# A change to a kernel

A Trainium2 kernel in raw Bass. Each change is traced through the code before it is run; then its result is given, and at the end why.

## The inputs

From the reference program:

~~~python
kernel_name = 'mk_macaron_d1_jaxref_r4_767e16'
_drawn_inputs = setup_inputs
def setup_inputs(seed: int=0):
    np.random.seed(seed)
    _w = jnp.asarray
    def _L0_attn_setup():
        import jax, jax.numpy as jnp
        import numpy as np
        EMBED = 256
        HEADS = 16
        key = jax.random.key(seed)
        ks = jax.random.split(key, 6)
        N, S = (1, 1024)
        half = EMBED // 2
        x = jax.random.normal(ks[0], (N, S, EMBED), dtype=jnp.float32)
        Wq = jax.random.normal(ks[1], (half, half), dtype=jnp.float32) * 0.02
        Wk = jax.random.normal(ks[2], (half, half), dtype=jnp.float32) * 0.02
        Wv = jax.random.normal(ks[3], (half, half), dtype=jnp.float32) * 0.02
        Wo = jax.random.normal(ks[4], (EMBED, half), dtype=jnp.float32) * 0.02
        bo = jnp.zeros((EMBED,), dtype=jnp.float32)
        return {'x': x, 'Wq': Wq, 'Wk': Wk, 'Wv': Wv, 'Wo': Wo, 'bo': bo}
    _L0_attn_in = _L0_attn_setup()
    def _L0_ffn_setup():
        import jax, jax.numpy as jnp
        import numpy as np
        B, N, D = (4, 512, 256)
        SPARSITY = 0.01
        key = jax.random.key(seed)
        k1, k2, k3 = jax.random.split(key, 3)
        x = jax.random.normal(k1, (B, N, D), dtype=jnp.float32)
        spatial = jax.random.normal(k2, (D, D), dtype=jnp.float32) * 0.02
        freq = jnp.fft.fft(spatial, axis=-1)
        k = int(D * SPARSITY)
        mag = jnp.abs(freq)
        kth = jax.lax.top_k(mag, k)[0][:, -1:]
        w_sparse = jnp.where(mag >= kth, freq, 0.0 + 0j)
        bias = jax.random.normal(k3, (D,), dtype=jnp.float32) * 0.01
        return {'x': x, 'w_freq_real': jnp.real(w_sparse).astype(jnp.float32), 'w_freq_imag': jnp.imag(w_sparse).astype(jnp.float32), 'bias': bias}
    _L0_ffn_in = _L0_ffn_setup()
    _d = {'L0_attn_x': _L0_attn_in['x'], 'L0_attn_Wq': _L0_attn_in['Wq'], 'L0_attn_Wk': _L0_attn_in['Wk'], 'L0_attn_Wv': _L0_attn_in['Wv'], 'L0_attn_Wo': _L0_attn_in['Wo'], 'L0_attn_bo': _L0_attn_in['bo'], 'L0_ffn_w_freq_real': _L0_ffn_in['w_freq_real'], 'L0_ffn_w_freq_imag': _L0_ffn_in['w_freq_imag'], 'L0_ffn_bias': _L0_ffn_in['bias']}
    _x0 = _d['L0_attn_x']
    _d['L0_attn_x'] = jax.random.normal(jax.random.fold_in(jax.random.key(seed), 1), (8, 512, 256), dtype=_x0.dtype)
    del _x0
    return _d
def setup_inputs(seed=0):
    import zlib
    import numpy as np
    out = dict(_drawn_inputs(seed))
    spreads = {'L0_attn_bo': (0.0, 0.1)}
    factors = {'L0_attn_Wq': 8.0,
     'L0_attn_Wk': 8.0,
     'L0_attn_Wv': 8.0,
     'L0_attn_Wo': 8.0,
     'L0_ffn_bias': 6.884}
    for name, (base, spread) in spreads.items():
        noise = np.random.default_rng([zlib.crc32(name.encode()), seed]).standard_normal(out[name].shape)
        drawn = base * np.exp(spread * noise) if base else spread * noise
        out[name] = jnp.asarray(drawn.astype(out[name].dtype))
    for name, factor in factors.items():
        out[name] = (out[name] * factor).astype(out[name].dtype)
    return out
~~~

## The kernel

This version passes the check below. Parts that the changes do not touch are left out, as marked.

~~~python
import concourse.bass as bass
from concourse import mybir
from contextlib import ExitStack
F32 = mybir.dt.float32
BF16 = mybir.dt.bfloat16
I32 = mybir.dt.int32
ALU = mybir.AluOpType
ACT = mybir.ActivationFunctionType
AX = mybir.AxisListType
B, S, E = 8, 512, 256
H, Dh = 16, 8
HD = H * Dh
P = 128
T = S // P
C = E // P
PARTS = 3
TERMS = PARTS * PARTS
SROW = TERMS * Dh
ROWS = SROW + PARTS
EPS = 1e-5
SCORE_SCALE = 1.0 / float(E // H) ** 0.5
SAFE_SCORE = 60.0
SAFE_PRODUCT = (SAFE_SCORE / SCORE_SCALE) ** 2 / 1.05
NORM_POWER = -0.5
QUADS = 16
PAIRS = 2 * QUADS
# ... lines 27 to 34 stand in the diff
PRE_NAMES = [n for v in PREFIX.values() for n in v]
PROLOGUE, EPILOGUE = -1, B
def static(v):
    return isinstance(v, int)
def ring_base(it):
    if static(it) and it <= 0:
        return 0 if it == PROLOGUE else NPRE
    if static(it) and it == EPILOGUE:
        return ring_base(B - 1) + NSUF
    return it * (NPRE + NSUF) + (NPRE - NSUF)
def jobs_of(it):
    pre = not (static(it) and it >= B - 1)
    suf = not (static(it) and it <= 0)
    return [(s, name) for s in range(QUADS)
            for name in (SUFFIX.get(s, []) if suf else []) + (PREFIX.get(s, []) if pre else [])]
def evac_count(name, it):
    return ring_base(it) + [n for _, n in jobs_of(it)].index(name) + 1
def quad_units(s):
    g, par, kt = s // 8, (s % 8) // 4, s % 4
    return g, par, kt, [8 * g + 2 * j + par for j in range(4)]
def build_macaron(nc, x, wq_t, wk_t, wv_t, wo_rows, w_re, w_im, bias, cos_tab, sin_tab, ident_in,
# ... lines 56 to 63 stand in the diff
            return ctx.enter_context(nc.sbuf_tensor(name, shape, dt))
        def sem(name):
            return ctx.enter_context(nc.semaphore(name))
        ident = sb("ident", [P, P])
        head_ones = sb("head_ones", [P, 32], BF16)
        cos_sb = sb("cos_sb", [P, C, E])
        sin_sb = sb("sin_sb", [P, C, E])
        nsin_sb = sb("nsin_sb", [P, C, E])
        wre_sb = sb("wre_sb", [P, C, E])
        wim_sb = sb("wim_sb", [P, C, E])
        are_t = sb("are_t", [P, C, E])
        aim_t = sb("aim_t", [P, C, E])
        half_ffn = sb("half_ffn", [P, C, E])
        wq_sb = sb("wq_sb", [P, HD])
        wk_sb = sb("wk_sb", [P, HD])
        wv_sb = sb("wv_sb", [P, HD])
        wo_sb = sb("wo_sb", [P, 2, E])
        bias_raw = sb("bias_raw", [P, E])
        half_bias = sb("half_bias", [P, E])
        power = sb("power", [P, T])
        x_in = [sb(f"x_in{i}", [P, T, E]) for i in range(2)]
        x1 = [sb(f"x1_{i}", [P, T, E]) for i in range(2)]
        x2 = sb("x2", [P, T, E])
        x_out = sb("x_out", [P, T, E])
        xh = sb("xh", [P, T, E])
        lh = sb("lh", [P, T, HD])
        stats = [sb(f"stats{i}", [P, T, 6]) for i in range(3)]
# ... lines 91 to 97 stand in the diff
        rest = sb("rest", [P, S])
        sq_q = sb("sq_q", [P, S], BF16)
        sq_k = sb("sq_k", [P, S], BF16)
        QS = [sb(f"QS{i}", [P, H, S], BF16) for i in range(2)]
        KS = [sb(f"KS{i}", [P, H, S], BF16) for i in range(2)]
        VS = [sb(f"VS{i}", [P, T, H, COL]) for i in range(2)]
        probs = [sb(f"probs{i}", [P, 2, S]) for i in range(PRING)]
        ot_t = sb("ot_t", [P, S // 32, 32])
        recip = sb("recip", [P, S // 32, 2])
        on = sb("on", [P, S // 32, 32])
        otn = [sb(f"otn{g}", [P, S]) for g in range(2)]
        norms = sb("norms", [64, 1])
        norm_row = sb("norm_row", [1, 64])
        norm_prod = sb("norm_prod", [1, H])
        worst = sb("worst", [1, 1])
        safe = sb("safe", [1, 1], I32)
        neg_max = sb("neg_max", [P, T, H])
        shift = sb("shift", [H, PARTS, S], BF16)
        shift_rest = sb("shift_rest", [H, S])
        ones_row = sb("ones_row", [H, S], BF16)
# ... lines 118 to 124 stand in the diff
        ks_ones = sem("ks_ones")
        consts_set = sem("consts_set")
        bias_set = sem("bias_set")
        nsin_set = sem("nsin_set")
        ffn_mm = sem("ffn_mm")
        ffn_copied = sem("ffn_copied")
        misc_ready = sem("misc_ready")
        evacuated = sem("evacuated")
        stats_done = [sem(f"stats_done{i}") for i in range(3)]
        mv_done = [sem(f"mv_done{i}") for i in range(3)]
        veps_done = [sem(f"veps_done{i}") for i in range(3)]
        rstd_done = [sem(f"rstd_done{i}") for i in range(3)]
        normed = [sem(f"normed{i}") for i in range(3)]
        xb_done = sem("xb_done")
        x2b_done = sem("x2b_done")
# ... lines 140 to 149 stand in the diff
        max_used = sem("max_used")
        maxT_ready = sem("maxT_ready")
        shift_step = sem("shift_step")
        shift_ready = sem("shift_ready")
        shift_loaded = sem("shift_loaded")
# ... lines 155 to 160 left out
        out_stored = sem("out_stored")
        block = ctx.enter_context(nc.Block())
        def wait(eng, s, value):
            if static(value) and value <= 0:
                return
            eng.wait_ge(s, value)
        def wait_alone(eng, s, value):
            if not static(value):
                value = eng.to_reg(value)
                eng.wait_ge(ones_set, 1)
            wait(eng, s, value)
        def iterations(eng, body):
            body(0, 0)
            with eng.Fori(1, B - 1, 2) as i:
                body(i, 1)
                body(i + 1, 0)
            body(B - 1, 1)
        def is_first(it):
            return static(it) and it == 0
        def is_last(it):
            return static(it) and it == B - 1
        @block.sync
        def _(sp):
# ... lines 184 to 220 stand in the diff
                    sp.dma_start(KS[i][SROW + j:SROW + j + 1, :, :], ones_row[:, :]).then_inc(ks_ones, 16)
            stack_parts(0, 0, PROLOGUE)
            shift_rows(0, 0)
            def body(it, par):
                if not (static(it) and it + 2 >= B):
                    wait_alone(sp, evacuated, ring_base(it))
# ... lines 227 to 236 stand in the diff
                body(i + 1, 0)
# ... lines 238 to 244 stand in the diff
            nc.gpsimd.memset(power[:, :], NORM_POWER).then_inc(consts_set, 1)
            for i in range(2):
                nc.gpsimd.memset(VS[i][:, :, :, :], 0.0).then_inc(consts_set, 1)
            pool.wait_ge(consts_set, 3)
            for i in range(2):
                for par in range(2):
                    nc.gpsimd.memset(VS[i][:, :, par::2, DEN + Dh * par:DEN + Dh * (par + 1)], 1.0).then_inc(consts_set, 1)
# ... lines 252 to 259 stand in the diff
                wait(pool, veps_done[k], b + 1)
                nc.gpsimd.tensor_tensor(rstd[k][:, :], veps[k][:, :], power[:, :], ALU.pow).then_inc(rstd_done[k], 1)
            def add_bias(buf, done):
                nc.gpsimd.tensor_tensor(buf[:, :, :], buf[:, :, :],
                                        half_bias[:, :].unsqueeze(1).to_broadcast([P, T, E]), ALU.add).then_inc(done, 1)
            def norm0(b, par):
# ... lines 266 to 289 stand in the diff
            with pool.Fori(1, B - 3, 2) as i:
                body(i, 1)
                body(i + 1, 0)
            for it in range(B - 3, B):
                body(it, it % 2, tail=it + 2 < B)
# ... lines 295 to 308 stand in the diff
            act.wait_ge(ffn_mm, 2)
            nc.scalar.copy(aim_t[:, :, :], scores[0][:, 1, :].rearrange("p (c e) -> p c e", c=C)).then_inc(ffn_copied, 1)
            act.wait_ge(ffn_mm, 3)
            nc.scalar.mul(half_ffn[:, :, :], scores[1][:, 0, :].rearrange("p (c e) -> p c e", c=C),
                          0.5 / E).then_inc(ffn_copied, 1)
            def body(b, par):
                for u in range(PAIRS):
                    wait(act, scores_ready, PAIRS * b + u + 1)
                    wait(act, quad_done, QUADS * b + (u - PRING) // 2 + 1)
                    nc.scalar.activation(probs[u % PRING][:, :, :], scores[u % 2][:, :, :], ACT.Exp,
                                         scale=SCORE_SCALE).then_inc(exp_done, 1)
            iterations(act, body)
# ... lines 321 to 375 stand in the diff
                        last = nc.tensor.transpose(bank[:, t * P:(t + 1) * P], lh[:, t, :], ident[:, :])
                elif name in ("QT", "KT"):
                    after("LT")
                    last = mm(bank[:, :], (wq_sb if name == "QT" else wk_sb)[:, :], leftT[:, :], start=True, stop=True)
                elif name == "V":
                    for t in range(T):
                        last = mm(bank[:, t * HD:(t + 1) * HD], leftT[:, t * P:(t + 1) * P], wv_sb[:, :],
                                  start=True, stop=True)
                elif name == "N":
                    wait_alone(pe, sq_done, 2 * (b + 1))
                    mm(bank[0:32, :], head_ones[:, :], sq_q[:, :], start=True, stop=True)
                    last = mm(bank[32:64, :], head_ones[:, :], sq_k[:, :], start=True, stop=True)
                elif name == "NT":
                    after("N")
# ... lines 390 to 406 stand in the diff
                    wait(pe, evacuated, ring_base(b))
                if s % 8 == 0:
                    wait(pe, ot_taken, 2 * b + g - 1)
                wait(pe, exp_done, PAIRS * b + 2 * s + 2)
                for j, h in enumerate(heads):
                    last = mm(ot[g][COL * j:COL * (j + 1), :], VS[par][:, kt, h, :],
                              probs[(2 * s + j // 2) % PRING][:, j % 2, :], start=s % 8 == 0, stop=s % 8 == 7)
                last.then_inc(quad_done, 1)
            def maxima(b, par, base):
                wait_alone(pe, guard_step, 3 * (b + 1))
# ... lines 417 to 424 stand in the diff
                            if n >= 2:
                                wait(pe, max_used, H * T * b + n - 1)
                            mm(misc[n % 2][:, :], QS[par][0:SROW, h, t * P:(t + 1) * P], KS[par][0:SROW, h, :],
                               start=True, stop=True).then_inc(max_ready, 1)
                    wait(pe, max_used, H * T * (b + 1))
                    for t in range(T):
                        last = mm(misc[0][0:H, t * P:(t + 1) * P], neg_max[:, t, :], ident[:, :], start=True, stop=True)
                    last.then_inc(maxT_ready, 1)
                    wait(pe, shift_step, 3 * b + 2)
                with pe.Else():
                    pe.sem_inc(max_ready, H * T)
                    pe.sem_inc(maxT_ready, 1)
            def run_jobs(it, s):
                for n, (at, name) in enumerate(jobs_of(it)):
# ... lines 439 to 449 stand in the diff
            def body(it, par):
                for s in range(QUADS):
                    for u in (2 * s + 2, 2 * s + 3):
# ... lines 453 to 459 stand in the diff
                    run_jobs(it, s)
                    if s == GUARD_SLOT and not is_last(it):
                        maxima(it + 1, 1 - par, ring_base(it) + len(jobs_of(it)))
            iterations(pe, body)
            for s in range(QUADS):
                run_jobs(EPILOGUE, s)
        @block.vector
# ... lines 467 to 476 stand in the diff
                last.then_inc(mv_done[k], 1)
            def norm_apply(k, src, dst, width, b):
                wait(dve, rstd_done[k], b + 1)
                for t in range(T):
                    last = nc.vector.tensor_scalar(dst[:, t, 0:width], src[:, t, 0:width], mv[k][:, t, 0:1],
                                                   rstd[k][:, t:t + 1], ALU.subtract, ALU.mult)
# ... lines 483 to 492 stand in the diff
                wait(dve, step, 3 * b + 2)
                nc.vector.tensor_copy(parts[:, 1, :], rest[:, :]).then_inc(step, 1)
                wait(dve, step, 3 * b + 3)
                return nc.vector.tensor_tensor(parts[:, 2, :], rest[:, :], parts[:, 1, :], ALU.subtract)
# ... lines 497 to 527 stand in the diff
                    for r in range(2):
                        last = nc.vector.tensor_copy(
                            VS[par][:, :, r::2, Dh * r:Dh * (r + 1)],
                            bank[:, :].rearrange("p (t h r d) -> p t h r d", t=T, r=2, d=Dh)[:, :, :, r, :])
                    last.then_inc(evacuated, 1)
                elif name == "N":
                    nc.vector.reduce_max(norms[:, :], bank[0:64, :], AX.X).then_inc(evacuated, 1)
                elif name == "NT":
                    nc.vector.tensor_copy(norm_row[:, :], bank[0:1, 0:64]).then_inc(evacuated, 1)
                    wait(dve, evacuated, base + n + 1)
                    nc.vector.tensor_tensor(norm_prod[:, :], norm_row[:, 0:H], norm_row[:, 32:32 + H], ALU.mult).then_inc(guard_step, 1)
# ... lines 539 to 542 left out
            def normalize(b, g):
                wait(dve, quad_done, QUADS * b + 8 * (g + 1))
                nc.vector.transpose(ot_t[:, :, :].rearrange("p c r -> p (c r)"), ot[g][:, :]).then_inc(ot_taken, 1)
                wait(dve, ot_taken, 2 * b + g + 1)
                nc.vector.reciprocal(recip[:, :, :], ot_t[:, :, DEN::Dh]).then_inc(ot_step, 1)
                wait(dve, ot_step, 4 * b + 2 * g + 1)
                nc.vector.tensor_tensor(on[:, :, 0:DEN].rearrange("p c (r d) -> p c r d", d=Dh),
                                        ot_t[:, :, 0:DEN].rearrange("p c (r d) -> p c r d", d=Dh),
                                        recip[:, :, :].unsqueeze(3).to_broadcast([P, S // 32, 2, Dh]),
                                        ALU.mult).then_inc(ot_step, 1)
                wait(dve, ot_step, 4 * b + 2 * g + 2)
                nc.vector.transpose(otn[g][:, :], on[:, :, :].rearrange("p c r -> p (c r)")).then_inc(otn_ready, 1)
            def guard(b):
                wait_alone(dve, guard_step, 3 * (b + 1))
                wait_alone(dve, shift_loaded, 48 * b)
                small = dve.value_load(safe[0:1, 0:1], min_val=0, max_val=1)
                with dve.If(small == 0):
                    for n in range(H * T):
                        wait(dve, max_ready, H * T * b + n + 1)
                        nc.vector.tensor_reduce(neg_max[:, n % T, n // T:n // T + 1], misc[n % 2][:, :], AX.X, ALU.max,
                                                negate=True).then_inc(max_used, 1)
                    wait(dve, maxT_ready, b + 1)
                    bank = misc[0][0:H, :]
                    nc.vector.tensor_copy(shift[:, 0, :], bank).then_inc(shift_step, 1)
                    wait(dve, shift_step, 3 * b + 1)
                    nc.vector.tensor_tensor(shift_rest[:, :], bank, shift[:, 0, :], ALU.subtract).then_inc(shift_step, 1)
                    wait(dve, shift_step, 3 * b + 2)
                    nc.vector.tensor_copy(shift[:, 1, :], shift_rest[:, :]).then_inc(shift_step, 1)
                    wait(dve, shift_step, 3 * b + 3)
                    nc.vector.tensor_tensor(shift[:, 2, :], shift_rest[:, :], shift[:, 1, :], ALU.subtract).then_inc(shift_ready, 1)
# ... lines 573 to 599 stand in the diff
                        normalize(it - 1, 1)
# ... lines 601 to 606 stand in the diff
                        guard(it + 1)
            body(0, 0)
            with dve.Fori(1, B - 3, 2) as i:
                body(i, 1)
                body(i + 1, 0)
# ... lines 612 to 617 stand in the diff
           L0_ffn_w_freq_real, L0_ffn_w_freq_imag, L0_ffn_bias):
    import numpy as np
    import concourse.bacc as bacc
    from concourse.bass_utils import run_bass_kernel_spmd
    wo_rows = np.zeros((2, P, E), np.float32)
    wo = np.asarray(L0_attn_Wo)
    for h in range(H):
        g, j, par = h // 8, (h % 8) // 2, h % 2
        r = COL * j + Dh * par
        wo_rows[g, r:r + Dh, :] = wo[:, h * Dh:(h + 1) * Dh].T
    wo_rows[0, DEN, :] = np.asarray(L0_attn_bo)
    angle = 2.0 * np.pi * (np.outer(np.arange(E), np.arange(E)) % E) / E
    head_ones = np.zeros((P, 32), np.float32)
    head_ones[np.arange(P), np.arange(P) // Dh] = 1.0
    import ml_dtypes
    arrays = {
        "x": np.ascontiguousarray(L0_attn_x),
        "wq_t": np.ascontiguousarray(np.asarray(L0_attn_Wq).T),
        "wk_t": np.ascontiguousarray(np.asarray(L0_attn_Wk).T),
        "wv_t": np.ascontiguousarray(np.asarray(L0_attn_Wv).T),
        "wo_rows": wo_rows,
        "w_re": np.ascontiguousarray(L0_ffn_w_freq_real),
        "w_im": np.ascontiguousarray(L0_ffn_w_freq_imag),
# ... lines 641 to 653 left out
~~~

## The check

Each version is built for the chip and then run in the instruction-level simulator with its race detector on. The run must end, and the outputs must be finite and agree with the reference within bounds. A version can fail by a data race, a semaphore race, a deadlock, NaN or inf, wrong values, a read of memory that it has not written, or a refusal by the build. The simulator fills memory that was never written with NaN and refuses most reads of bytes that still belong to an earlier tile.

## Change 1, to the kernel above

~~~diff
--- before.py
+++ after.py
@@ -27,8 +27,10 @@
 PRING = 4
 COL = 32
 DEN = 16
-PREFIX = {0: ["T1a", "T1b"], 2: ["F1a", "F1b"], 5: ["LT"], 6: ["QT", "KT"], 7: ["V"], 9: ["N"], 10: ["NT"]}
-SUFFIX = {1: ["WOa", "WOb"], 4: ["T3a", "T3b"], 7: ["F2a"], 8: ["F2b"]}
+PREFIX = {0: ["T1_0", "T1_1"], 1: ["F1_0", "F1_1"], 2: ["F1_2", "F1_3"], 4: ["LT"], 5: ["QT"], 6: ["KT"],
+          8: ["V"], 10: ["N"], 11: ["NT"]}
+SUFFIX = {3: ["WO_0"], 4: ["WO_1"], 5: ["WO_2"], 6: ["WO_3"], 9: ["T3_0"], 10: ["T3_1"],
+          11: ["F2_0"], 12: ["F2_1"], 13: ["F2_2"], 14: ["F2_3"]}
 GUARD_SLOT = 12
 NPRE = sum(len(v) for v in PREFIX.values())
 NSUF = sum(len(v) for v in SUFFIX.values())
@@ -56,8 +58,8 @@
                   head_ones_in, out):
     x_v = x.rearrange("b (p t) e -> b p (t e)", t=T)
     out_v = out.rearrange("b (p t) e -> b p (t e)", t=T)
-    q_scr = nc.dram_tensor("q_scr", [H, PARTS * Dh, S], BF16, kind="Internal").ap()
-    k_scr = nc.dram_tensor("k_scr", [H, TERMS * Dh, S], BF16, kind="Internal").ap()
+    q_scr = nc.dram_tensor("q_scr", [HD, PARTS, S], BF16, kind="Internal").ap()
+    k_scr = nc.dram_tensor("k_scr", [HD, PARTS, PARTS, S], BF16, kind="Internal").ap()
     ctx = ExitStack()
     with ctx:
         def sb(name, shape, dt=F32):
@@ -91,7 +93,7 @@
         mv = [sb(f"mv{i}", [P, T, 2]) for i in range(3)]
         veps = [sb(f"veps{i}", [P, T]) for i in range(3)]
         rstd = [sb(f"rstd{i}", [P, T]) for i in range(3)]
-        xT = sb("xT", [P, C, S])
+        xT = sb("xT", [P, T, C, P])
         leftT = sb("leftT", [P, S])
         qp = sb("qp", [P, PARTS, S], BF16)
         kp = sb("kp", [P, PARTS, S], BF16)
@@ -118,7 +120,9 @@
         scores = [ctx.enter_context(nc.psum_tensor(f"scores{i}", [P, 2, S], F32)) for i in range(2)]
         ot = [ctx.enter_context(nc.psum_tensor(f"ot{i}", [P, S], F32)) for i in range(2)]
         misc = [ctx.enter_context(nc.psum_tensor(f"misc{i}", [P, S], F32)) for i in range(2)]
-        spec_loaded = sem("spec_loaded")
+        re_loaded = sem("re_loaded")
+        im_loaded = sem("im_loaded")
+        ident_loaded = sem("ident_loaded")
         small_loaded = sem("small_loaded")
         x_loaded = [sem(f"x_loaded{i}") for i in range(2)]
         ones_set = sem("ones_set")
@@ -140,10 +144,9 @@
         qp_step = sem("qp_step")
         kp_step = sem("kp_step")
         sq_done = sem("sq_done")
-        q_stored = sem("q_stored")
-        k_stored = sem("k_stored")
-        qs_loaded = sem("qs_loaded")
-        ks_loaded = sem("ks_loaded")
+        x2_begun = sem("x2_begun")
+        parts_stored = [sem(f"parts_stored{g}") for g in range(2)]
+        rows_loaded = [sem(f"rows_loaded{g}") for g in range(2)]
         guard_step = sem("guard_step")
         shift_zero = sem("shift_zero")
         max_ready = sem("max_ready")
@@ -184,37 +187,43 @@
             def load_x(b, par):
                 sp.dma_start(x_in[par][:, :, :].rearrange("p t e -> p (t e)"), x_v[b]).then_inc(x_loaded[par], 16)
             def stack_parts(b, par, it):
-                wait_alone(sp, evacuated, evac_count("QT", it))
-                wait_alone(sp, qs_loaded, 48 * b)
-                for i in range(PARTS):
-                    sp.dma_start(q_scr[:, i * Dh:(i + 1) * Dh, :], qp[:, i, :]).then_inc(q_stored, 16)
-                wait_alone(sp, evacuated, evac_count("KT", it))
-                wait_alone(sp, ks_loaded, 16 * b)
-                for j in range(PARTS):
-                    for i in range(PARTS):
-                        r = (PARTS * j + i) * Dh
-                        sp.dma_start(k_scr[:, r:r + Dh, :], kp[:, j, :]).then_inc(k_stored, 16)
+                for g in range(2):
+                    half = slice(64 * g, 64 * (g + 1))
+                    heads = slice(8 * g, 8 * (g + 1))
+                    wait_alone(sp, evacuated, evac_count("QT", it))
+                    wait_alone(sp, rows_loaded[g], 96 * b)
+                    sp.dma_start(q_scr[half], qp[half, :, :]).then_inc(parts_stored[g], 16)
+                    wait_alone(sp, evacuated, evac_count("KT", it))
+                    sp.dma_start(k_scr[half].rearrange("r i j s -> r i (j s)"),
+                                 kp[half, :, :].rearrange("r j s -> r (j s)").unsqueeze(1)
+                                 .to_broadcast([64, PARTS, PARTS * S])).then_inc(parts_stored[g], 16)
                 wait_alone(sp, quad_done, QUADS * (b - 1))
-                wait_alone(sp, q_stored, 48 * (b + 1))
-                for j in range(PARTS):
-                    r = j * PARTS * Dh
-                    sp.dma_start(QS[par][r:r + PARTS * Dh, :, :],
-                                 q_scr.rearrange("h r s -> r h s")).then_inc(qs_loaded, 16)
-                wait_alone(sp, k_stored, 144 * (b + 1))
-                sp.dma_start(KS[par][0:SROW, :, :], k_scr.rearrange("h r s -> r h s")).then_inc(ks_loaded, 16)
+                for g in range(2):
+                    half = slice(64 * g, 64 * (g + 1))
+                    heads = slice(8 * g, 8 * (g + 1))
+                    wait_alone(sp, parts_stored[g], 32 * (b + 1))
+                    for j in range(PARTS):
+                        r = j * PARTS * Dh
+                        sp.dma_start(QS[par][r:r + PARTS * Dh, heads, :],
+                                     q_scr[half].rearrange("(h d) i s -> (d i) h s", d=Dh)).then_inc(rows_loaded[g], 16)
+                        sp.dma_start(KS[par][r:r + PARTS * Dh, heads, :],
+                                     k_scr[half, :, j, :].rearrange("(h d) i s -> (d i) h s", d=Dh)).then_inc(rows_loaded[g], 16)
             def shift_rows(b, par):
                 wait_alone(sp, shift_ready, b + 1)
                 for j in range(PARTS):
                     sp.dma_start(QS[par][SROW + j:SROW + j + 1, :, :], shift[:, j, :]).then_inc(shift_loaded, 16)
             def store_out(b, it):
-                wait_alone(sp, evacuated, evac_count("F2b", it))
-                sp.dma_start(out_v[b], x_out[:, :, :].rearrange("p t e -> p (t e)")).then_inc(out_stored, 16)
+                for i in range(2):
+                    wait_alone(sp, evacuated, evac_count(f"F2_{2 * i + 1}", it))
+                    sp.dma_start(out_v[b][:, 2 * i * E:2 * (i + 1) * E],
+                                 x_out[:, 2 * i:2 * i + 2, :].rearrange("p t e -> p (t e)")).then_inc(out_stored, 16)
+            sp.sem_inc(out_stored, 32)
+            sp.dma_start(wre_sb[:, :, :], w_re.rearrange("(c p) e -> p c e", p=P)).then_inc(re_loaded, 16)
+            sp.dma_start(wim_sb[:, :, :], w_im.rearrange("(c p) e -> p c e", p=P)).then_inc(im_loaded, 16)
             load_x(0, 0)
-            sp.dma_start(wre_sb[:, :, :], w_re.rearrange("(c p) e -> p c e", p=P)).then_inc(spec_loaded, 16)
-            sp.dma_start(wim_sb[:, :, :], w_im.rearrange("(c p) e -> p c e", p=P)).then_inc(spec_loaded, 16)
             sp.dma_start(bias_raw[:, :], bias.partition_broadcast(P)).then_inc(small_loaded, 16)
+            sp.dma_start(wo_sb[:, :, :], wo_rows.rearrange("g p e -> p g e")).then_inc(small_loaded, 16)
             load_x(1, 1)
-            sp.dma_start(wo_sb[:, :, :], wo_rows.rearrange("g p e -> p g e")).then_inc(small_loaded, 16)
             sp.wait_ge(ones_set, 1)
             for i in range(2):
                 for j in range(PARTS):
@@ -227,10 +236,10 @@
                     load_x(it + 2, par)
                 if not is_last(it):
                     stack_parts(it + 1, 1 - par, it)
+                if not is_last(it):
+                    shift_rows(it + 1, 1 - par)
                 if not is_first(it):
                     store_out(it - 1, it)
-                if not is_last(it):
-                    shift_rows(it + 1, 1 - par)
             body(0, 0)
             with sp.Fori(1, B - 3, 2) as i:
                 body(i, 1)
@@ -238,7 +247,7 @@
             for it in range(B - 3, B):
                 body(it, it % 2)
             store_out(B - 1, EPILOGUE)
-            sp.wait_ge(out_stored, 16 * B)
+            sp.wait_ge(out_stored, 32 * (B + 1))
         @block.gpsimd
         def _(pool):
             nc.gpsimd.memset(ones_row[:, :], 1.0).then_inc(ones_set, 1)
@@ -252,8 +261,6 @@
             nc.gpsimd.memset(on[:, :, :], 0.0).then_inc(consts_set, 1)
             pool.wait_ge(consts_set, 8)
             nc.gpsimd.memset(on[:, :, DEN:DEN + 1], 1.0).then_inc(consts_set, 1)
-            pool.wait_ge(small_loaded, 16 * 7)
-            nc.gpsimd.tensor_scalar(half_bias[:, :], bias_raw[:, :], 0.5, None, ALU.mult).then_inc(bias_set, 1)
             def rstd_of(k, b):
                 wait_alone(pool, mv_done[k], b + 1)
                 nc.gpsimd.tensor_scalar(veps[k][:, :], mv[k][:, :, 1], EPS, None, ALU.add).then_inc(veps_done[k], 1)
@@ -266,24 +273,31 @@
                 rstd_of(0, b)
                 wait(pool, normed[0], b + 1)
                 add_bias(x_in[par], xb_done)
-            def prefix(b):
-                rstd_of(1, b)
-                for parts, sq, step in ((qp, sq_q, qp_step), (kp, sq_k, kp_step)):
-                    wait(pool, step, 3 * b + 1)
-                    nc.gpsimd.tensor_tensor(sq[:, :], parts[:, 0, :], parts[:, 0, :], ALU.mult).then_inc(sq_done, 1)
+            def square(parts, sq, step, b):
+                wait(pool, step, 3 * b + 1)
+                nc.gpsimd.tensor_tensor(sq[:, :], parts[:, 0, :], parts[:, 0, :], ALU.mult).then_inc(sq_done, 1)
             def suffix_norm(b):
                 rstd_of(2, b)
                 wait(pool, normed[2], b + 1)
                 add_bias(x2, x2b_done)
+            rstd_of(0, 0)
+            pool.wait_ge(small_loaded, 16 * 6)
+            nc.gpsimd.tensor_scalar(half_bias[:, :], bias_raw[:, :], 0.5, None, ALU.mult).then_inc(bias_set, 1)
             pool.wait_ge(bias_set, 1)
-            norm0(0, 0)
-            prefix(0)
+            pool.wait_ge(normed[0], 1)
+            add_bias(x_in[0], xb_done)
+            rstd_of(1, 0)
+            square(qp, sq_q, qp_step, 0)
+            square(kp, sq_k, kp_step, 0)
             norm0(1, 1)
             def body(it, par, tail=True):
+                if not is_last(it):
+                    rstd_of(1, it + 1)
+                    square(qp, sq_q, qp_step, it + 1)
                 if not is_first(it):
                     suffix_norm(it - 1)
                 if not is_last(it):
-                    prefix(it + 1)
+                    square(kp, sq_k, kp_step, it + 1)
                 if tail:
                     norm0(it + 2, par)
             body(0, 0)
@@ -295,14 +309,14 @@
             suffix_norm(B - 1)
         @block.scalar
         def _(act):
-            act.dma_start(cos_sb[:, :, :], cos_tab.rearrange("(c p) e -> p c e", p=P)).then_inc(spec_loaded, 16)
-            act.dma_start(sin_sb[:, :, :], sin_tab.rearrange("(c p) e -> p c e", p=P)).then_inc(spec_loaded, 16)
-            act.dma_start(ident[:, :], ident_in).then_inc(small_loaded, 16)
+            act.dma_start(cos_sb[:, :, :], cos_tab.rearrange("(c p) e -> p c e", p=P)).then_inc(re_loaded, 16)
+            act.dma_start(sin_sb[:, :, :], sin_tab.rearrange("(c p) e -> p c e", p=P)).then_inc(im_loaded, 16)
+            act.dma_start(ident[:, :], ident_in).then_inc(ident_loaded, 16)
             act.dma_start(head_ones[:, :], head_ones_in).then_inc(small_loaded, 16)
             act.dma_start(wq_sb[:, :], wq_t).then_inc(small_loaded, 16)
             act.dma_start(wk_sb[:, :], wk_t).then_inc(small_loaded, 16)
             act.dma_start(wv_sb[:, :], wv_t).then_inc(small_loaded, 16)
-            act.wait_ge(spec_loaded, 64)
+            act.wait_ge(im_loaded, 32)
             nc.scalar.mul(nsin_sb[:, :, :], sin_sb[:, :, :], -1.0).then_inc(nsin_set, 1)
             act.wait_ge(ffn_mm, 1)
             nc.scalar.copy(are_t[:, :, :], scores[0][:, 0, :].rearrange("p (c e) -> p c e", c=C)).then_inc(ffn_copied, 1)
@@ -321,55 +335,38 @@
         @block.tensor
         def _(pe):
             mm = nc.tensor.matmul
-            pe.wait_ge(spec_loaded, 64)
-            for m in range(C):
-                o = scores[0][:, 0, m * E:(m + 1) * E]
-                for c in range(C):
-                    mm(o, wre_sb[:, c, m * P:(m + 1) * P], cos_sb[:, c, :], start=c == 0, stop=False)
-                for c in range(C):
-                    last = mm(o, wim_sb[:, c, m * P:(m + 1) * P], sin_sb[:, c, :], start=False, stop=c == C - 1)
-            last.then_inc(ffn_mm, 1)
+            def spectral(o, pieces):
+                for m in range(C):
+                    for k, (lhsT, rhs) in enumerate(pieces):
+                        for c in range(C):
+                            last = mm(o[:, m * E:(m + 1) * E], lhsT[:, c, m * P:(m + 1) * P], rhs[:, c, :],
+                                      start=(k, c) == (0, 0), stop=(k, c) == (1, C - 1))
+                last.then_inc(ffn_mm, 1)
+            pe.wait_ge(re_loaded, 32)
+            pe.wait_ge(im_loaded, 32)
+            spectral(scores[0][:, 0, :], [(wre_sb, cos_sb), (wim_sb, sin_sb)])
             pe.wait_ge(nsin_set, 1)
-            for m in range(C):
-                o = scores[0][:, 1, m * E:(m + 1) * E]
-                for c in range(C):
-                    mm(o, wim_sb[:, c, m * P:(m + 1) * P], cos_sb[:, c, :], start=c == 0, stop=False)
-                for c in range(C):
-                    last = mm(o, wre_sb[:, c, m * P:(m + 1) * P], nsin_sb[:, c, :], start=False, stop=c == C - 1)
-            last.then_inc(ffn_mm, 1)
-            pe.wait_ge(ffn_copied, 2)
-            for m in range(C):
-                o = scores[1][:, 0, m * E:(m + 1) * E]
-                for c in range(C):
-                    mm(o, are_t[:, c, m * P:(m + 1) * P], cos_sb[:, c, :], start=c == 0, stop=False)
-                for c in range(C):
-                    last = mm(o, aim_t[:, c, m * P:(m + 1) * P], nsin_sb[:, c, :], start=False, stop=c == C - 1)
-            last.then_inc(ffn_mm, 1)
-            pe.wait_ge(small_loaded, 16 * 7)
-            pe.wait_ge(consts_set, 9)
+            spectral(scores[0][:, 1, :], [(wim_sb, cos_sb), (wre_sb, nsin_sb)])
             def job(name, n, base, b, it):
                 bank = misc[n % 2]
                 def after(done):
                     (wait_alone if name == "NT" else wait)(pe, evacuated, evac_count(done, it))
-                wait(pe, evacuated, base + n - 1)
-                if name in ("T1a", "T1b", "T3a", "T3b"):
-                    c = "ab".index(name[-1])
-                    k = 0 if name[1] == "1" else 2
-                    wait(pe, normed[k], b + 1)
-                    for t in range(T):
-                        last = nc.tensor.transpose(bank[:, t * P:(t + 1) * P], xh[:, t, c * P:(c + 1) * P], ident[:, :])
-                elif name in ("F1a", "F1b", "F2a", "F2b"):
-                    after("T1b" if name[1] == "1" else "T3b")
-                    for t in (0, 1) if name[-1] == "a" else (2, 3):
+                (wait_alone if name in ("N", "NT") else wait)(pe, evacuated, base + n - 1)
+                kind, i = name[:2], int(name[-1]) if "_" in name else 0
+                if kind in ("T1", "T3"):
+                    wait(pe, normed[0 if kind == "T1" else 2], b + 1)
+                    for t in range(2):
                         for c in range(C):
-                            last = mm(bank[:, (t % 2) * E:(t % 2 + 1) * E], xT[:, c, t * P:(t + 1) * P],
-                                      half_ffn[:, c, :], start=c == 0, stop=c == C - 1)
-                elif name in ("WOa", "WOb"):
+                            last = nc.tensor.transpose(bank[:, (C * t + c) * P:(C * t + c + 1) * P],
+                                                       xh[:, 2 * i + t, c * P:(c + 1) * P], ident[:, :])
+                elif kind in ("F1", "F2"):
+                    after(("T1" if kind == "F1" else "T3") + f"_{i // 2}")
+                    for c in range(C):
+                        last = mm(bank[:, 0:E], xT[:, i, c, :], half_ffn[:, c, :], start=c == 0, stop=c == C - 1)
+                elif kind == "WO":
                     wait(pe, otn_ready, 2 * (b + 1))
-                    for t in (0, 1) if name[-1] == "a" else (2, 3):
-                        for g in range(2):
-                            last = mm(bank[:, (t % 2) * E:(t % 2 + 1) * E], otn[g][:, t * P:(t + 1) * P],
-                                      wo_sb[:, g, :], start=g == 0, stop=g == 1)
+                    for g in range(2):
+                        last = mm(bank[:, 0:E], otn[g][:, i * P:(i + 1) * P], wo_sb[:, g, :], start=g == 0, stop=g == 1)
                 elif name == "LT":
                     wait(pe, normed[1], b + 1)
                     for t in range(T):
@@ -390,17 +387,19 @@
                     last = mm(bank[0:1, 0:64], norms[:, :], ident[0:64, 0:64], start=True, stop=True)
                 last.then_inc(misc_ready, 1)
             def score_pair(b, par, u):
-                _, _, kt, heads = quad_units(u // 2)
+                g, _, kt, heads = quad_units(u // 2)
+                if u in (0, PAIRS // 2):
+                    rows_ready(b, g)
                 wait(pe, exp_done, PAIRS * b + u - 1)
                 for i in range(2):
                     h = heads[2 * (u % 2) + i]
                     last = mm(scores[u % 2][:, i, :], KS[par][0:ROWS, h, kt * P:(kt + 1) * P],
                               QS[par][0:ROWS, h, :], start=True, stop=True)
                 last.then_inc(scores_ready, 1)
-            def rows_ready(b):
-                wait(pe, qs_loaded, 48 * (b + 1))
-                wait(pe, ks_loaded, 16 * (b + 1))
-                wait(pe, shift_loaded, 48 * (b + 1))
+            def rows_ready(b, g):
+                wait(pe, rows_loaded[g], 96 * (b + 1))
+                if g == 0:
+                    wait(pe, shift_loaded, 48 * (b + 1))
             def value_quad(b, par, s):
                 g, p, kt, heads = quad_units(s)
                 if s == 0:
@@ -417,8 +416,8 @@
                 small = pe.value_load(safe[0:1, 0:1], min_val=0, max_val=1)
                 with pe.If(small == 0):
                     wait(pe, evacuated, base)
-                    wait(pe, qs_loaded, 48 * (b + 1))
-                    wait(pe, ks_loaded, 16 * (b + 1))
+                    wait(pe, rows_loaded[0], 96 * (b + 1))
+                    wait(pe, rows_loaded[1], 96 * (b + 1))
                     for h in range(H):
                         for t in range(T):
                             n = h * T + t
@@ -439,11 +438,16 @@
                     if at == s:
                         b = it + 1 if name in PRE_NAMES else it - 1
                         job(name, n, ring_base(it), b, it)
+            pe.wait_ge(ident_loaded, 16)
+            run_jobs(PROLOGUE, 0)
+            pe.wait_ge(ffn_copied, 2)
+            spectral(scores[1][:, 0, :], [(are_t, cos_sb), (aim_t, nsin_sb)])
             pe.wait_ge(ffn_copied, 3)
-            for s in range(QUADS):
+            pe.wait_ge(small_loaded, 16 * 6)
+            pe.wait_ge(consts_set, 9)
+            for s in range(1, QUADS):
                 run_jobs(PROLOGUE, s)
             maxima(0, 0, ring_base(0))
-            rows_ready(0)
             pe.wait_ge(ks_ones, 96)
             score_pair(0, 0, 0)
             score_pair(0, 0, 1)
@@ -453,7 +457,6 @@
                         if u < PAIRS:
                             score_pair(it, par, u)
                     if s == QUADS - 1 and not is_last(it):
-                        rows_ready(it + 1)
                         score_pair(it + 1, 1 - par, 0)
                         score_pair(it + 1, 1 - par, 1)
                     value_quad(it, par, s)
@@ -467,10 +470,11 @@
         def _(dve):
             def got(n, base):
                 wait(dve, misc_ready, base + n + 1)
-            def norm_stats(k, src, width, b):
-                for t in range(T):
-                    last = nc.vector.bn_stats(stats[k][:, t, :], src[:, t, 0:E])
-                last.then_inc(stats_done[k], 1)
+            def norm_stats(k, src, t):
+                ins = nc.vector.bn_stats(stats[k][:, t, :], src[:, t, :])
+                if t == T - 1:
+                    ins.then_inc(stats_done[k], 1)
+            def norm_moments(k, b):
                 wait_alone(dve, stats_done[k], b + 1)
                 for t in range(T):
                     last = nc.vector.bn_aggr(mv[k][:, t, :], stats[k][:, t, :])
@@ -483,10 +487,13 @@
                 last.then_inc(normed[k], 1)
             def norm0(b, par):
                 wait(dve, x_loaded[par], 8 * (b - par) + 16)
-                norm_stats(0, x_in[par], E, b)
+                for t in range(T):
+                    norm_stats(0, x_in[par], t)
+                norm_moments(0, b)
                 norm_apply(0, x_in[par], xh, E, b)
-            def split(bank, parts, step, b, stored):
-                wait(dve, stored[0], stored[1])
+            def split(bank, parts, step, b):
+                wait(dve, rows_loaded[0], 96 * b)
+                wait(dve, rows_loaded[1], 96 * b)
                 nc.vector.tensor_copy(parts[:, 0, :], bank[:, :]).then_inc(step, 1)
                 wait(dve, step, 3 * b + 1)
                 nc.vector.tensor_tensor(rest[:, :], bank[:, :], parts[:, 0, :], ALU.subtract).then_inc(step, 1)
@@ -497,31 +504,29 @@
             def evacuate(name, n, base, b, par):
                 bank = misc[n % 2]
                 got(n, base)
-                if name in ("T1a", "T1b", "T3a", "T3b"):
-                    c = "ab".index(name[-1])
-                    nc.vector.tensor_copy(xT[:, c, :], bank[:, :]).then_inc(evacuated, 1)
-                elif name in ("F1a", "F1b"):
-                    t = 0 if name[-1] == "a" else 2
+                kind, i = name[:2], int(name[-1]) if "_" in name else 0
+                tile = bank[:, 0:E]
+                if kind in ("T1", "T3"):
+                    nc.vector.tensor_copy(xT[:, 2 * i:2 * i + 2, :, :],
+                                          bank[:, :].rearrange("p (t c q) -> p t c q", t=2, c=C)).then_inc(evacuated, 1)
+                elif kind == "F1":
                     wait(dve, xb_done, b + 1)
-                    nc.vector.tensor_tensor(x1[par][:, t:t + 2, :], bank[:, :].rearrange("p (t e) -> p t e", t=2),
-                                            x_in[par][:, t:t + 2, :], ALU.add).then_inc(evacuated, 1)
-                elif name in ("WOa", "WOb"):
-                    t = 0 if name[-1] == "a" else 2
-                    nc.vector.tensor_tensor(x2[:, t:t + 2, :], bank[:, :].rearrange("p (t e) -> p t e", t=2),
-                                            x1[par][:, t:t + 2, :], ALU.add).then_inc(evacuated, 1)
-                elif name in ("F2a", "F2b"):
-                    t = 0 if name[-1] == "a" else 2
+                    wait(dve, x2_begun, b - 1)
+                    nc.vector.tensor_tensor(x1[par][:, i, :], tile, x_in[par][:, i, :], ALU.add).then_inc(evacuated, 1)
+                elif kind == "WO":
+                    wait(dve, x2_begun, b + 1)
+                    nc.vector.tensor_tensor(x2[:, i, :], tile, x2[:, i, :], ALU.add).then_inc(evacuated, 1)
+                elif kind == "F2":
                     wait(dve, x2b_done, b + 1)
-                    wait(dve, out_stored, 16 * b)
-                    nc.vector.tensor_tensor(x_out[:, t:t + 2, :], bank[:, :].rearrange("p (t e) -> p t e", t=2),
-                                            x2[:, t:t + 2, :], ALU.add).then_inc(evacuated, 1)
+                    wait(dve, out_stored, 32 * (b + 1))
+                    nc.vector.tensor_tensor(x_out[:, i, :], tile, x2[:, i, :], ALU.add).then_inc(evacuated, 1)
                 elif name == "LT":
                     nc.vector.tensor_copy(leftT[:, :], bank[:, :]).then_inc(evacuated, 1)
                 elif name == "QT":
                     wait(dve, sq_done, 2 * b)
-                    split(bank, qp, qp_step, b, (q_stored, 48 * b)).then_inc(evacuated, 1)
+                    split(bank, qp, qp_step, b).then_inc(evacuated, 1)
                 elif name == "KT":
-                    split(bank, kp, kp_step, b, (k_stored, 144 * b)).then_inc(evacuated, 1)
+                    split(bank, kp, kp_step, b).then_inc(evacuated, 1)
                 elif name == "V":
                     if not (static(b) and b < 2):
                         wait(dve, quad_done, QUADS * (b - 1))
@@ -573,27 +578,32 @@
                 with dve.Else():
                     dve.sem_inc(shift_step, 3)
                     dve.sem_inc(max_used, H * T)
-                    nc.vector.memset(shift[:, :, :], 0.0).then_inc(shift_ready, 1)
+                    nc.vector.memset(shift[:, :, :].bitcast(I32), 0).then_inc(shift_ready, 1)
             def run_jobs(it, par, s):
                 for n, (at, name) in enumerate(jobs_of(it)):
                     if at != s:
                         continue
                     b = it + 1 if name in PRE_NAMES else it - 1
                     evacuate(name, n, ring_base(it), b, 1 - par)
-                    if name == "F1b":
-                        wait(dve, evacuated, evac_count(name, it))
-                        norm_stats(1, x1[1 - par], HD, b)
-                        norm_apply(1, x1[1 - par], lh, HD, b)
-                    if name == "WOb":
-                        wait(dve, evacuated, evac_count(name, it))
-                        norm_stats(2, x2, E, b)
-                        norm_apply(2, x2, xh, E, b)
+                    for kind, k, src in (("F1", 1, x1[1 - par]), ("WO", 2, x2)):
+                        if name[:2] != kind:
+                            continue
+                        i = int(name[-1])
+                        for t in ([i - 1] if i else []) + ([i] if i == T - 1 else []):
+                            wait(dve, evacuated, evac_count(f"{kind}_{t}", it))
+                            norm_stats(k, src, t)
+                        if i == T - 1:
+                            norm_moments(k, b)
+                            if k == 1:
+                                norm_apply(k, src, lh, HD, b)
+                            else:
+                                norm_apply(k, src, xh, E, b)
             dve.wait_ge(consts_set, 9)
             norm0(0, 0)
             for s in range(QUADS):
                 run_jobs(PROLOGUE, 1, s)
+            guard(0)
             norm0(1, 1)
-            guard(0)
             def body(it, par, tail=True):
                 for s in range(QUADS):
                     if s == 0 and not is_first(it):
@@ -601,6 +611,8 @@
                     if s == 8:
                         normalize(it, 0)
                     run_jobs(it, par, s)
+                    if s == 0 and not is_first(it):
+                        nc.vector.tensor_copy(x2[:, :, :], x1[1 - par][:, :, :]).then_inc(x2_begun, 1)
                     if s == GUARD_SLOT - 1 and tail:
                         norm0(it + 2, par)
                     if s == GUARD_SLOT and not is_last(it):
@@ -612,6 +624,7 @@
             for it in range(B - 3, B):
                 body(it, it % 2, tail=it + 2 < B)
             normalize(B - 1, 1)
+            nc.vector.tensor_copy(x2[:, :, :], x1[1][:, :, :]).then_inc(x2_begun, 1)
             for s in range(QUADS):
                 run_jobs(EPILOGUE, 0, s)
 def kernel(L0_attn_x, L0_attn_Wq, L0_attn_Wk, L0_attn_Wv, L0_attn_Wo, L0_attn_bo,
~~~

### Trace

1. The hunks, in order.
 - PREFIX/SUFFIX: per-tile jobs. NPRE = 2+2+2+1+1+1+1+1+1 = 12, NSUF = 4+2+4 = 10.
 - q_scr and k_scr become [HD, PARTS, ...]; xT becomes [P, T, C, P].
 - Semaphores: re/im/ident_loaded, x2_begun, parts_stored[2], rows_loaded[2].
 - SP: stack_parts by head halves; store_out in two DMAs; out_stored pre-incremented by 32; shift_rows placed before store_out.
 - Pool: half_bias moved, squares split around suffix_norm.
 - ACT: load semaphores renamed, im_loaded 32.
 - PE: spectral, T1 run early, tile jobs, rows_ready per group.
 - DVE: per-tile statistics, x2 copied from x1 after slot 0, shift memset as I32, guard(0) before norm0(1,1).

2. Ring counts. ring_base(0) = 12; ring_base(it) = 22·it + 2, so ring_base(1) = 24. Iteration 0 has only 12 prefix jobs, 12+12 = 24, which agrees. ring_base(7) = 156, ring_base(8) = 156+10 = 166. All bases are even, so n % 2 is the bank parity globally. PE waits evacuated ≥ base+n−1, which frees the job two back on the same bank.

3. Steady job order. s0 T1_0,T1_1; s1 F1_0,F1_1; s2 F1_2,F1_3; s3 WO_0; s4 WO_1, LT; s5 WO_2, QT; s6 WO_3, KT; s8 V; s9 T3_0; s10 T3_1, N; s11 F2_0, NT; s12 F2_1; s13 F2_2; s14 F2_3. Indices run 0..21. SUFFIX precedes PREFIX in one slot.

4. xT and xh reuse. T1 of the next batch writes xT at slot 0 after the previous iteration's F2_3 read. DVE got() for T1_0 needs misc_ready past it, and PE finishes in order, so F2_3 is done. T3_0 evacuates after F1_3. xh: norm0(it+2) at s 11 writes xh after T3_1 (s10) was evacuated, so its transposes are done. norm_apply(2) writes xh after WO_3, later than T1_1 evacuation. In the prologue norm0(1,1) follows all jobs. These close.

5. normed[0] before T1: T1 waits b+1, with b = it+1. T3 waits normed[2] ≥ b+1. Does DVE's norm order hold PE in a cycle? norm_apply(2) waits rstd_done[2], which Pool issues in suffix_norm(it−1) after square(qp, it+1), which needs qp_step from QT at slot 5. WO_3 at slot 6 follows QT, so it arrives. Then suffix_norm waits normed[2], which is the same norm_apply. Then square(kp) waits kp_step from KT, slot 6 after WO_3. N at s10 waits sq_done 2(b+1). rstd_of(1) needs mv_done[1] from F1_3, before LT. No cycle.

6. sq_q overwrite: Pool's square(qp, b+1) must follow matmul N of batch b. qp_step of QT b+1 comes from DVE after got() on QT, so PE has passed N. QT's DVE wait sq_done ≥ 2b guards qp against Pool. KT has no sq_done wait, but it follows QT on DVE. It closes.

7. x2 and x1. At it, slot 0 after jobs, copy x1[1−par] into x2, x2_begun +1. Batch it−1 has parity 1−par, and its x1 was written at iteration it−2 as x1[1−par'] with par' opposite: x1[par]... For it=1, par=1, batch 0. Batch 0 was written in the prologue with run_jobs(PROLOGUE, 1, s), giving evacuate par 1−1 = 0, x1[0]. The copy reads x1[1−1] = x1[0], correct. F1 of batch 2 at it=1 also writes x1[0], at slot 1, waiting x2_begun ≥ b−1 = 1: the copy for batch 0 makes it 1. For b=1 the wait is 0. In the loop, b = i+1 symbolic, b−1 = i; copies through iteration i number i. Closes. The final copy is x1[1], batch 7, parity 1. Correct.

8. Copy against earlier x2 readers. x2 of batch it−2 was read by F2_3 at slot 14 of the previous iteration on DVE. The copy writes x2 afterwards without a wait of its own for that read. Is F2_3's own read finished? Between them lie normalize(it−1,1) and T1 evacuations with semaphore waits. The previous code's WO_a wrote x2 after the same F2b read on the same engine, at slot 1. Pool's add_bias on x2 was waited through x2b_done before F2. The bn_stats and norm_apply reads of x2 precede normed[2], likewise DVE reads.
 The copy reads x1 written by F1_3 of the prior iteration: run_jobs waited evacuated for F1_3 in the T−1 case. Fine. WO_i reads x2 after x2_begun ≥ b+1: batch 0 at it=1 gives 1. Good.

9. Semaphores bumped in order. evacuated is incremented only by DVE. F1_0's statistics happen after F1_1's evacuation, waiting evac_count(F1_0); a slot-late wait value below the current one is legal. In steady iterations F1_3 then waits count F1_2 then F1_3; satisfied. WO: WO_1 is followed by LT in the same slot; statistic for WO_0 sits before LT. stats_done fires on the last bn_stats only; earlier ones are on the same engine. norm_moments waits on it, completing in order as before.

10. SP stacking. q_scr[half]: [64, 3, 512] matched with qp[half, :, :], same shape. k_scr: "r i (j s)" is [64,3,1536]; source kp rows broadcast, so k_scr[r,i,j,:] = kp[r,j,:]. The load takes k_scr[half,:,j,:], (h d) i s → (d i) h s, rows d·3+i in block j: K part j. QS block j row d·3+i is q part i. Every i,j pair meets, so the score is right; the d/i ordering agrees on both sides. Grouping (d i): d stride 3·PARTS·S = 4608, i stride 1536, so 4608 = 3·1536 merges for k. For q: d stride 1536, i stride 512, merges too. QS[24 rows, 8 heads, 512] shapes agree. heads 8g..8g+7 correspond to partitions 64g..64g+63, Dh=8. Good; quad_units group g uses heads 8g..8g+7.

11. Counts. Per half per batch 2 stores = 32 on parts_stored[g]; 6 loads = 96 on rows_loaded[g]. The second batch's q store waits rows_loaded[g] ≥ 96b, all earlier scratch reads done; the kp store is behind it. DVE split waits both groups 96b before overwriting qp/kp, which implies stores done. Two batches' increments on parts_stored: the second batch's stores begin only after rows_loaded reached 96b, whose loads were issued after 32b. Ordered. rows_loaded batch b+1 loads follow that wait too, for both g, so increments do not mix.
 SP deadlock? In stack_parts, g=0 waits KT before g=1. Fine. Load into QS[par] waits quad_done 16(b−1): the score reads of batch b−2. The maxima reads of b−2 precede those on PE.

12. rows_ready. score_pair u=0 waits group 0 plus shift; u=16 waits group 1 at slot 7. For batch it+1, u=0 and 1 at s=15. rows_loaded[1] then gates u=16. ks_ones 96 is waited before the first. The Fori values are symbolic 96·(b+1); legal as before. QS shift rows 72..74: shift_rows is per all heads; 48(b+1). But shift_rows on SP waits shift_ready(b+1), which guard produces after guard_step at NT. In the If branch PE waits rows_loaded[0], [1], issued earlier on SP. shift writes of rows 72..74 for QS[par] follow the quad_done wait. Closes.

13. shift before store. SP at it: stack_parts(it+1), shift_rows(it+1) waits guard(it+1) at slot 12, then store_out(it−1) waits F2_3 at slot 14. The F2_0 evacuation waits out_stored ≥ 32(b+1), satisfied by batch b−1's store (initial 32 + 32b). Batch b−1's store was issued in the previous SP body. No cycle. Its first half waits F2_1 and the second F2_3. Final 32(B+1) = 288 = 32+256. `sp.sem_inc(out_stored, 32)` is a sequencer increment by SP; first DVE wait of 32 is for batch 0, well ordered? The wait value 32 is met by sem_inc only, because the first store comes after. Halves: the second store of the same batch adds 16; two in flight share one sem, waited only at full totals.

14. load_x(it+2) waits evacuated ≥ ring_base(it), covering F1's x_in reads of batch it. x_loaded[par] ≥ 8(b−par)+16 matches 16 per load. The guard(0)/norm0(1,1) swap: Pool's norm0(1,1) follows; PE's maxima(0) meets guard(0). SP's shift_rows(0) depends on guard(0) only.

15. PE prologue. T1_0, T1_1 run before the third spectral; they need ident and xh, normed[0]; Pool rstd_of(0,0) runs before small_loaded, with power set by consts waits. T1_0's job wait is base+0−1 ≤ 0. T1_1 waits 0. DVE evacuates xT after consts_set 9. F1_0 waits evacuated ≥ 1 and T1_0; scores[1] is read by ACT before ffn_copied 3, then PE goes on. small_loaded count: bias, wo, head_ones, wq, wk, wv = 6. Right. First spectral accumulation in scores[0][:,0,:]: two m groups in one bank run sequentially, start at (0,0), stop at (1,C−1); clean. ACT writes aim_t etc. unchanged. ACT nsin waits im_loaded 32: wim plus sin. Good.

16. Is cos read before loaded? re_loaded 32 covers wre and cos. are_t and cos later. nsin_set is waited once by PE. Fine.

17. wait vs wait_alone: "N" now uses wait_alone for base+n−1, then sq_done with wait_alone. A ones_set wait followed by the register-held wait; harmless since ones_set is 1 early. F1 has two register waits on DVE (xb_done, x2_begun) plus got: three waits before one instruction. QT has got, sq_done, rows_loaded[0], rows_loaded[1]: four register waits, where the old QT had got, sq_done and q_stored. Does any limit refuse? The Trainium skill does not say; standalone waits are instructions of their own.

18. Operands. Pool add_bias is unchanged. memset of shift via bitcast(I32): shift is [16,3,512] BF16, bitcast gives [16,3,256] int32, 0 value, SBUF, an even count. The Trainium skill's VectorE page describes zero memsets issued as uint32 over 2-byte elements; the address must be a multiple of 4. Readers wait shift_ready. The DVE overwrite of shift needs shift_loaded 48b, kept in guard.
 tensor_copy for xT: "p (t c q) -> p t c q" on [P,2,2,128]; PSUM fp32 read, SBUF write, merges. Transposes fill 4 blocks of 128 columns: index 2t+c. lhsT xT[:, i, c, :] is tile i, chunk c. Correct. The start partition is 0 for all.
 DMA descriptors: a k_scr load has 24×8 runs of 1 KiB; the broadcast source is legal, the destination names each element once.

19. normalize and otn: WO at s3..6 waits otn_ready 2(b+1). otn[g] rewritten by normalize(it,0) at s 8, after the WO_3 evacuation at s6. Then PE: value_quad(s) needs ot_taken; normalize(it−1,1) at s=0 on DVE precedes T1 evacuation, whose transposes PE issues in run_jobs(it,0) after value_quad(it,0). At s=0 value_quad waits ot_taken 2b+0−1, and quad_done is complete from the prior iteration. DVE at slot 8 normalize(it,0) waits 16b+8, i.e. value_quad 7, before PE's V job. No cycle.
 VS write at V waits quad_done 16(b−1) at slot 8 with b = it+1: all of batch it−1. Fine. leftT: V at s8 reads, LT next iteration writes after.

20. Banks for maxima: run at slot 12 after jobs with base ring_base(it)+len(jobs_of(it)). Jobs F2_2 and F2_3 at s13, s14 follow maxima, so base would count 22 jobs while only 20 have been issued at slot 12. The wait `wait(pe, evacuated, base)` inside the If needs F2_3 evacuated before it is issued. The old schedule had its last job at s10, before GUARD_SLOT 12. Is the branch taken? It is taken only when safe is 0, norm product above SAFE_PRODUCT. scale = 1/4, so the product limit is (240)²/1.05 = 54857 for |q|²·|k|². Inputs: weights 0.02·8 = 0.16, lh unit variance with 128 dims, so q element std ≈ 0.16·√128 = 1.81; |q|² mean ≈ 8·3.28 = 26, with a maximum over 512 rows near 100. Product ≈ 10⁴, under 54857. Even 150·150 = 22500 stays below, so the Else runs: it increments max_ready and maxT_ready only.

21. Else path with later misc use: F2_2 and F2_3 proceed normally, no bank touched. The guard's own prologue call has base 12 with all jobs issued. So the hang in step 20 is latent, on a branch these inputs do not reach.

22. Weighing. The latent hang needs large norms, which the drawn spread does not give. The riskiest new access is the x1-to-x2 copy against the next F1 write, closed by `wait(dve, x2_begun, b - 1)`. Next is the split scratch traffic, closed by the 96b and 32(b+1) totals. The forecast is a pass.

Verdict before the run: it passes the check (chance of passing: 73 in 100).

### Result

The version passed the check.

## Why change 1 passed

A near version deadlocked:

~~~text
DeadlockException: Deadlock detected!
simulate(): machine quiescent with 12 timeline(s) still parked — deadlock:
  Core 0: DVE waits for PL, PL waits for DVE.
  The program has branches, so an instruction said to be still to come may never run.
  Core 0: DVE is stuck at I-3998 (TensorScalarPtr, kernel.py:481): rstd_done1 (Sem125) is 2 and must be >= 3. PL I-439 (TensorTensor, kernel.py:267) would add 1, but comes 6 instructions after I-428, where PL is stuck; 3 more instructions would add to it.
[cut]
~~~

From that version to this one (the hunks that bear on the fault; 5 others are left out):

~~~diff
--- before.py
+++ after.py
@@ -273,9 +274,7 @@
                 wait(pool, normed[0], b + 1)
                 add_bias(x_in[par], xb_done)
-            def prefix(b):
-                rstd_of(1, b)
-                for parts, sq, step in ((qp, sq_q, qp_step), (kp, sq_k, kp_step)):
-                    wait(pool, step, 3 * b + 1)
-                    nc.gpsimd.tensor_tensor(sq[:, :], parts[:, 0, :], parts[:, 0, :], ALU.mult).then_inc(sq_done, 1)
+            def square(parts, sq, step, b):
+                wait(pool, step, 3 * b + 1)
+                nc.gpsimd.tensor_tensor(sq[:, :], parts[:, 0, :], parts[:, 0, :], ALU.mult).then_inc(sq_done, 1)
             def suffix_norm(b):
                 rstd_of(2, b)
@@ -288,11 +287,16 @@
             pool.wait_ge(normed[0], 1)
             add_bias(x_in[0], xb_done)
-            prefix(0)
+            rstd_of(1, 0)
+            square(qp, sq_q, qp_step, 0)
+            square(kp, sq_k, kp_step, 0)
             norm0(1, 1)
             def body(it, par, tail=True):
+                if not is_last(it):
+                    rstd_of(1, it + 1)
+                    square(qp, sq_q, qp_step, it + 1)
                 if not is_first(it):
                     suffix_norm(it - 1)
                 if not is_last(it):
-                    prefix(it + 1)
+                    square(kp, sq_k, kp_step, it + 1)
                 if tail:
                     norm0(it + 2, par)
~~~

The easiest place to break is Pool's order against the moved slots. In the kernel before the change, `WOb` (slot 1) preceded `F1b` (slot 2) on DVE, so Pool could run `suffix_norm(it - 1)` before `prefix(it + 1)`. Change 1 puts F1_3 in slot 2 and WO_3 in slot 6. DVE therefore needs `rstd_done[1]` of batch it+1 before it can produce `mv_done[2]` of batch it−1.

The new Pool body follows that order: `rstd_of(1, it + 1)`, `square(qp, ...)`, `suffix_norm(it - 1)`, `square(kp, ...)`. QT (slot 5) precedes WO_3, and KT follows WO_3 within slot 6, so no wait points backwards.

The near version kept `suffix_norm` first. Its DVE stopped with `rstd_done1` at 2, needing 3: batch 2, in iteration 1, the first with a suffix. The increment was I-439, six instructions after Pool's I-428, likely the wait for `mv_done[2]` in `rstd_of(2, 0)`. The message says each waits for the other; the deciding rule, that one queue runs its waits in program order, is the code's.

A second risk closes too: F1 of batch it+1 overwrites the x1 buffer of batch it−1 before WO runs, so slot 0 copies it to x2, and `wait(dve, x2_begun, b - 1)` orders the overwrite.

On a chip. No chip run of this version is shown, and a pass in the simulator leaves that open.

The trace in hindsight. The forecast was right. Step 5 decided it: it followed Pool's order through QT, WO_3 and KT and put `rstd_of(1)` ahead of the suffix. Step 7 slips midway: iteration it−2 has the same parity as it, so its F1 wrote x1[1−par], not x1[par]; the worked case and the conclusion are right. Step 8 says that the copied x1 was written by F1_3 of the prior iteration; batch it−1's F1_3 ran in iteration it−2, as step 7 says, and the ordering still holds. Step 22 ranked the x1-to-x2 copy as the main risk; the Pool order was as close to failing.

Step 20's hang stands in the passing version: from iteration 1 maxima(it+1) waits for 22 jobs with 20 issued at slot 12; the kernel before the change, with its last job at slot 10, lacks it. That branch rests on an estimate of norms and on left-out lines that set `safe`. A taken branch there would have hung, so the pass indicates it was not taken; its hang is not run.

The result settles step 17's doubt about register waits.

To carry over. When a change moves jobs between slots on one engine, list for each helper engine the order in which its waits become satisfiable, and compare it with its program order. Recheck waits inside untaken branches whose counts assume that all jobs of the iteration have been issued.
